# A change to a kernel

A Trainium2 kernel in raw Bass. Each change is traced through the code before it is run; then its result is given, and at the end why.

## The inputs

From the reference program:

~~~python
kernel_name = 'mk_macaron_d1_jaxref_r8_c119d0'
~~~

The reference program's inputs, by name, type and shape:

~~~text
L0_attn_hidden_states: float32 [4, 512, 256]
L0_attn_wq_a: float32 [256, 64]
L0_attn_q_a_norm_w: float32 [64]
L0_attn_wq_b: float32 [64, 2048]
L0_attn_wkv_a: float32 [256, 128]
L0_attn_kv_a_norm_w: float32 [64]
L0_attn_wkv_b: float32 [64, 2048]
L0_attn_wo: float32 [1024, 256]
L0_ffn_gate_kernel: float32 [256, 8]
L0_ffn_w0_kernel: float32 [8, 256, 512]
L0_ffn_w1_kernel: float32 [8, 256, 512]
L0_ffn_wo_kernel: float32 [8, 512, 256]
~~~

## The kernel

This version passes the check below. Parts that the changes do not touch are left out, as marked.

~~~python
import math
from contextlib import ExitStack, contextmanager
import numpy as np
import concourse.bass as bass
from concourse import mybir
F32 = mybir.dt.float32
F32R = mybir.dt.float32r
I32 = mybir.dt.int32
U32 = mybir.dt.uint32
ALU = mybir.AluOpType
ACT = mybir.ActivationFunctionType
AX = mybir.AxisListType
P = 128
B, S, D = 4, 512, 256
T = B * S
NT = T // P
GT = S // P
NG = NT // GT
KC = D // P
E, TOPK, MLP = 8, 2, 512
MC = MLP // P
# ... lines 22 to 26 left out
WEXP = 2 * KC * MLP + MC * D
WPIECE = WEXP // 3
NH, HD, ROPE = 16, 64, 64
# ... lines 30 to 32 left out
NPAIR = B * PAIRS
# ... lines 34 to 54 left out
C_HALF = C_STEP + NT
C_KCOS = C_HALF + NT
# ... lines 57 to 60 left out
def constants():
# ... lines 62 to 68 left out
    c[:, C_STEP:C_STEP + NT] = np.arange(NT) * P
    c[:, C_HALF:C_HALF + NT] = -0.5
# ... lines 71 to 75 left out
    ids = (np.arange(NT)[None, :] * P + np.arange(P)[:, None]).astype(np.int32)
# ... lines 77 to 88 left out
    def step(self, ins):
        ins.then_inc(self.sem, 1)
        self.done += 1
    def settle(self):
        self.eng.wait_ge(self.sem, self.it * self.per + self.done)
def build(nc, x_in, wq_a, qn_w, wq_b, wkv_a, kvn_w, wkv_b, wo, gate, w0, w1, wout, const, ids_in, out):
# ... lines 95 to 97 left out
    atd = nc.dram_tensor("attended_transposed", [B * PAIRS * P, S], F32, kind="Internal").ap()
    ctx = ExitStack()
    with ctx:
# ... lines 101 to 107 left out
        wraw = sb("expert_weights", [P, 2, WEXP])
        whi = sb("expert_weights_high", [P, 2 * WEXP], F32R)
        wlo = sb("expert_weights_low", [P, 2 * WEXP], F32R)
        parts = sb("split_rows_and_inner", [P, 2 * (3 * D + MLP)], F32R)
        cst = sb("constants", [P, C_ALL])
        ids = sb("token_ids", [P, NT], I32)
# ... lines 114 to 124 left out
        shared = sb("shared", [P, F32_SHARED + F32R_SHARED])
        split = nc.alloc_sbuf_tensor_at("shared_split", [P, F32R_SHARED], F32R, offset=shared_at + 4 * F32_SHARED)
# ... lines 127 to 141 left out
        def split_area(t, at, shape):
            n = int(np.prod(shape))
            names = "abcd"[:len(shape)]
            return t[:, at:at + n].rearrange(f"p ({' '.join(names)}) -> p {' '.join(names)}", **dict(zip(names, shape)))
# ... lines 146 to 148 left out
        minus_half = cst[:, C_HALF:C_HALF + NT]
# ... lines 150 to 153 left out
        mv = tiny([NT, 2])
        veps = tiny([NT])
        rstd = tiny([NT])
# ... lines 157 to 172 left out
        cnt = tiny([E])
        over = tiny([E, NT])
# ... lines 175 to 177 left out
        cnt_i = tiny([E], I32)
# ... lines 179 to 189 left out
        rvar = tiny([GT, 3])
        rrms = tiny([GT, 3])
# ... lines 192 to 195 left out
        xall = area(0, [NT, D])
        o = NT * D
# ... lines 198 to 212 left out
        kEh, kOh, cq = (split_area(whi, k * B * S, [B, S]) for k in range(3))
        kEl, kOl = (split_area(wlo, k * B * S, [B, S]) for k in range(2))
        vh, vl = (split_area(wlo, 2 * B * S + k * B * GT * HD, [B, GT, HD]) for k in range(2))
        m = F32_SHARED
        xnT = area(m, [KC, S])
        proj = area(m + 1024, [GT, 3 * HD])
        psq = area(m + 1792, [GT, 3 * HD])
        keys = area(m + 2560, [GT, 3 * HD])
        cqn = area(m + 3328, [GT, P])
        rt = [area(m + 3840 + k * GT * HALF, [GT, HALF]) for k in range(4)]
        prob = [area(k * S, [S]) for k in range(2)]
# ... lines 224 to 237 stand in the diff
        late = wraw[:, :, :].rearrange("p a n -> p (a n)")
        attl = [late[:, 0:PAIRS * S].rearrange("p (a n) -> p a n", a=PAIRS), area(F32_SHARED, [PAIRS, S])]
        x2group = [late[:, PAIRS * S + k * GT * D:PAIRS * S + (k + 1) * GT * D].rearrange("p (a n) -> p a n", a=GT)
                   for k in range(2)]
        xTr = [wvo[:, 0:KC * S // D, :].rearrange("p a n -> p (a n)").rearrange("p (c n) -> p c n", c=KC),
               area(F32_SHARED + PAIRS * S, [KC, S])]
        const_in, x_in_sem = sem("const_in"), sems("x_group_in", NG)
        attw_in, xd_copied = sem("attw_in"), sem("xd_copied")
        zrow_ready = sem("zrow_ready")
        own_v, own_a = sem("own_v"), sem("own_a")
        veps_ready, rstd_ready = sems("veps_ready", 3), sems("rstd_ready", 3)
# ... lines 249 to 255 left out
        carry_ready, counts_psum, tables_ready, tails_zeroed = sems("carry_ready", 2), sems("counts_psum", 2), sems("tables_ready", 2), sems("tails_zeroed", 2)
        slots_in = [sems(f"slots_in{f}_", 3) for f in range(2)]
        w_in, whi_ready, wlo_ready = sems("expert_in", 2), sems("expert_high", 2), sems("expert_low", 2)
# ... lines 259 to 269 left out
        proj_psum, proj_sb, var2_ready, rms_ready = sem("proj_psum"), sem("proj_sb"), sem("var2_ready"), sem("rms_ready")
        keys_ready, kT_psum = sem("keys_ready"), sem("kT_psum")
        k_high, k_low, v_split = sem("keys_high"), sem("keys_low"), sem("values_split")
# ... lines 273 to 275 left out
        qz_high, qz_low, rope_high, rope_low = sem("qz_high"), sem("qz_low"), sem("rope_high"), sem("rope_low")
# ... lines 277 to 310 left out
        def _(sp):
# ... lines 312 to 314 left out
            for g in range(NG):
                sp.dma_start(xall[:, g * GT:(g + 1) * GT, :],
# ... lines 317 to 325 left out
            def load_expert(f, e):
                to = wraw[:, bass.ds(e % 2, 1), :].rearrange("p a n -> p (a n)")
                for at, w, chunks, n in ((0, w0, KC, MLP), (KC * MLP, w1, KC, MLP), (2 * KC * MLP, wout, MC, D)):
                    sp.dma_start(to[:, at:at + chunks * n].rearrange("p (c n) -> p c n", c=chunks),
                                 w[bass.ds(e, 1)].rearrange("a (c p) n -> p (a c) n", p=P)).then_inc(w_in[f], 16)
            load_expert(0, 0)
            load_expert(0, 1)
            sp.dma_start(xd, x_in.rearrange("b s d -> (b s) d")).then_inc(xd_copied, 16)
            sp.wait_ge(zrow_ready, 2)
            for k in range(SPARE):
                at = E * REGION + k * P
                sp.dma_start(xs[at:at + P, :], zrow[:, :]).then_inc(tails_zeroed[0], 16)
            def moe(f):
                sp.wait_ge(tables_ready[f], 1)
                for e in range(E):
                    n = sp.value_load(cnt_i[0:1, e:e + 1], min_val=0, max_val=T)
                    sp.dma_start(xs[bass.ds(n + e * REGION, P), :], zrow[:, :]).then_inc(tails_zeroed[f], 16)
# ... lines 343 to 351 stand in the diff
                        sp.wait_ge(tag_sb[f], t - 2)
# ... lines 353 to 358 stand in the diff
                        load_rows(t + 2, (k + 2) % 3, not isinstance(i, int) or t > 0)
                    if is_first(i, k):
                        return
                    e = sp.value_load(load_tab[0:1, bass.ds(t, 1)], min_val=0, max_val=E - 2)
                    with sp.If(e > 0):
                        sp.wait_ge(wlo_ready[f], e * 3)
                        sp.wait_ge(w_in[f], e * 48 + 48)
                        load_expert(f, e + 1)
                expert_steps(sp, step)
                for v in range(3):
                    sp.wait_ge(added[f][v], 16 * TILES // 3)
            moe(0)
            for i in range(NG // 2):
                for u in range(2):
                    sp.wait_ge(xn_ready[1], i * 2)
                    sp.dma_start(xgroup[u], xd[bass.ds((i * 2 + u) * S, S), :]
                                 .rearrange("(t p) d -> p t d", p=P)).then_inc(x_in_sem[u], 16)
            def store(p, par, ready):
                at = sp.snap(p * P) if not isinstance(p, int) else p * P
                sp.wait_ge(att_ready, ready)
                sp.dma_start(atd[bass.ds(at, P), :], att[par]).then_inc(att_stored[par], 16)
            def spread(p, par):
                at = p if isinstance(p, int) else sp.snap(p)
                sp.wait_ge(invT_sb, p + 1)
                sp.dma_start(invd[bass.ds(at, 1), :].rearrange("a (k q) -> (a k) q", k=8), invT).then_inc(inv_stored, 16)
                sp.wait_ge(inv_stored, (p + 1) * 16)
                for hh in range(2):
                    sp.dma_start(inv[par][hh * HD:(hh + 1) * HD], invd[bass.ds(at, 1), hh * S:(hh + 1) * S].to_broadcast([HD, S])).then_inc(inv_in[par], 16)
# ... lines 387 to 415 left out
            for g in range(NG):
                sp.wait_ge(x2_ready, g * GT + GT)
                sp.dma_start(out[g].rearrange("(t p) d -> p t d", p=P), x2group[g % 2]).then_inc(out_stored[g % 2], 16)
                if g + 2 < NG:
                    load_attended(g + 2)
                    load_x(g + 2)
            for u in range(2):
                sp.wait_ge(out_stored[u], 16 * NG // 2)
            sp.wait_ge(xn_ready[2], NG)
            load_expert(1, 0)
            load_expert(1, 1)
            moe(1)
        @block.gpsimd
        def _(pool):
            nc.gpsimd.memset(zrow[:, 0:D + 1], 0.0).then_inc(zrow_ready, 1)
            nc.gpsimd.memset(zrow[:, D + 1:ROW].bitcast(I32), SKIP).then_inc(zrow_ready, 1)
            def root(n, at, count):
                nc.gpsimd.tensor_tensor(rstd[:, bass.ds(at, count)], veps[:, bass.ds(at, count)],
                                        minus_half[:, 0:count], ALU.pow).then_inc(rstd_ready[n], 1)
            def scatter(f, g):
# ... lines 436 to 438 left out
                for k in range(TOPK):
                    for j in range(GT):
                        nc.gpsimd.indirect_dma_start(
                            out=xs, out_offset=bass.IndirectOffsetOnAxis(ap=slot[u][:, k, j:j + 1], axis=0),
                            in_=rows[u][:, j, k, :], in_offset=None).then_inc(scattered[f][u], 16)
            def add_results(f, dst):
                def turn(i):
                    for v in range(3):
                        pool.wait_ge(y_sb[f], i * 3 + v + 1)
                        prev = (v - 1) % 3
                        pool.wait_ge(added[f][prev], (i + (v > 0)) * 16)
                        pool.sem_inc(add_due[f], 1)
                        nc.gpsimd.indirect_dma_start(
                            out=dst, out_offset=bass.IndirectOffsetOnAxis(
                                ap=tag[v][:, 1:2].bitcast(U32), axis=0),
                            in_=ysb[v], in_offset=None, bounds_check=T - 1, oob_is_err=False,
                            compute_op=ALU.add).then_inc(added[f][v], 16)
                turn(0)
# ... lines 457 to 483 stand in the diff
                if used is not None:
                    pool.wait_ge(qz_psum, used)
                nc.gpsimd.tensor_copy(wch, src).then_inc(wc_high, 1)
                pool.wait_ge(wc_high, p + 1)
                pool.sem_inc(wc_low_due, 1)
                nc.gpsimd.tensor_tensor(wcl, src, wch.bitcast(F32), ALU.subtract).then_inc(wcur_ready, 1)
            def load_values(p, par, used):
                if used is not None:
                    pool.wait_ge(o_psum, used)
                high, low = (src[:, bass.ds(p // PAIRS, 1), :, :] for src in (vh, vl))
                nc.gpsimd.tensor_copy(vcur[par][:, :, :, HD:2 * HD], high.to_broadcast([P, 2, GT, HD]))
                nc.gpsimd.tensor_copy(vcur[par][:, 0, :, :].rearrange("p t (n c) -> p t n c", n=3)[:, :, 0:3:2, :],
                                      low.rearrange("p a t n -> p t a n").to_broadcast([P, GT, 2, HD])).then_inc(vcur_ready, 1)
# ... lines 497 to 501 left out
            def rope_lower(p, par):
                for hh in range(2):
# ... lines 504 to 507 left out
                    nc.gpsimd.tensor_tensor(ql[par][hh][rows_], rope[rows_], qh[par][hh][rows_].bitcast(F32),
                                            ALU.subtract).then_inc(rope_low, 1)
                pool.wait_ge(rope_low, p * 2 + 2)
            def add_lower(p, par):
                pool.wait_ge(raw_sb, p * 2 + 2)
                pool.wait_ge(rawl_sb, p * 2 + 2)
                nc.gpsimd.tensor_tensor(raw[par], raw[par], rawl[par], ALU.add).then_inc(raw_added, 1)
            def multiply(p, par, fills, stored):
                if stored is not None:
                    pool.wait_ge(att_stored[par], stored)
                pool.wait_ge(inv_in[par], fills * 32)
                pool.wait_ge(raw_added, p + 1)
# ... lines 520 to 534 stand in the diff
            def pair(p, par, half):
                last = among(p, NPAIR - 1)
                if not last:
                    rope_sum(p + 1, True)
                if not among(p, 0, 1):
                    multiply(p - 2, par, half, None if among(p, 2, 3) else (half - 1) * 16)
                if not among(p, NPAIR - 2, NPAIR - 1):
                    load_weights(p + 2, p + 2)
                if not last:
                    rope_lower(p + 1, 1 - par)
                if not among(p, 0):
                    add_lower(p - 1, 1 - par)
                if not last:
                    load_values(p + 1, 1 - par, None if among(p, 0) else p * 4)
# ... lines 549 to 558 left out
            pool.wait_ge(veps_ready[2], 1)
            root(2, 0, GT)
            for g in range(NG):
                if g + 1 < NG:
                    pool.wait_ge(veps_ready[2], g + 2)
                    root(2, 0, GT)
                scatter(1, g)
            for u in range(2):
                pool.wait_ge(out_stored[u], 16 * NG // 2)
# ... lines 568 to 571 left out
        def _(act):
            own = Steps(act, own_a)
            def copy_rows(f, g):
                act.wait_ge(xn_ready[2 * f], g + 1)
                nc.scalar.copy(rows[g % 3][:, :, 1, 0:D], rows[g % 3][:, :, 0, 0:D]).then_inc(xn_copied[f], 1)
            def xt_out(n, g, dst, freed):
                act.wait_ge(xn_psum[n], g * 2 + 1)
                act.wait_ge(freed, g)
                nc.scalar.copy(dst[:, 0, :], bank[0][:, :]).then_inc(xn_sb0[n], 1)
# ... lines 581 to 585 left out
            for g in range(NG):
                if g + 1 < NG:
                    copy_rows(0, g + 1)
                choice_exp(0, g)
                if g + 1 < NG:
                    xt_out(0, g + 1, xTr[0], logits_psum[0])
            act.wait_ge(scattered[0][2], 16 * GT * TOPK)
            act.wait_ge(attw_in, 16 * 9)
            own.step(nc.scalar.activation(stage_q, stage_q, ACT.Copy, scale=norm_w[:, 0:1]))
            own.step(nc.scalar.activation(stage_kv, stage_kv, ACT.Copy, scale=norm_w[0:HD, 1:2]))
            own.settle()
            nc.scalar.mul(stage_q, stage_q, SCALE).then_inc(scaled_w, 1)
            for k, dst in enumerate((qnT, qnT, knT, knT, vT, vT)):
# ... lines 599 to 618 stand in the diff
                    nc.scalar.copy(xTh[:, v, :, :].rearrange("p c n -> p (c n)"), bank[0][:, 0:D]).then_inc(xth_sb[f], 1)
                def it_high(t):
                    act.wait_ge(it_psum[f], t + 1)
                    nc.scalar.copy(interTh[:, :, :].rearrange("p c n -> p (c n)"), bank[6][:, :]).then_inc(ith_sb[f], 1)
                def step(i, k):
                    t = i * 3 + k
                    if is_first(i, k):
                        xt_high(0, 0)
                    else:
                        e = act.value_load(split_tab[0:1, bass.ds(t, 1)], min_val=0, max_val=E - 1)
                        it_high(t - 1)
                        with act.If(e > 0):
                            act.wait_ge(w_in[f], e * 48 + 48)
                            split_high(f, e, 0)
                    act.wait_ge(h0_psum[f], t + 1)
                    nc.scalar.activation(gated, bank[4][:, :], ACT.Silu).then_inc(silu_ready[f], 1)
                    if not is_last(i, k):
                        xt_high(t + 1, (k + 1) % 3)
                    if not is_first(i, k):
                        with act.If(e > 0):
# ... lines 639 to 649 stand in the diff
            xt_out(1, 0, xnT, proj_psum)
            for g in range(NG):
                act.wait_ge(proj_psum, g + 1)
                act.wait_ge(keys_ready, g)
                nc.scalar.copy(proj[:, 0:2, :].rearrange("p t n -> p (t n)"), bank[2][:, 0:6 * HD]).then_inc(proj_sb, 1)
                if g + 1 < NG:
                    xt_out(1, g + 1, xnT, proj_psum)
                act.wait_ge(kT_psum, g + 1)
                nc.scalar.copy(kEh[:, g, :], bank[4][:, :]).then_inc(k_high, 1)
                nc.scalar.copy(kOh[:, g, :], bank[5][:, :]).then_inc(k_high, 1)
                nc.scalar.copy(cq[:, g, :], bank[6][:, :]).then_inc(k_high, 1)
# ... lines 661 to 667 left out
            def high_probs(p, k, first):
# ... lines 669 to 671 left out
                nc.scalar.copy(pTh[k // 2 % 2][:, :, (k % 2) * P:(k % 2 + 1) * P],
                               bank[4 + k % 2][:, :].rearrange("p (c n) -> p c n", c=GT)).then_inc(pT_high, 1)
            def queries_latent(p, par, hh):
                act.wait_ge(qz_psum, p + 1)
                rows_ = (slice(HD, P), slice(0, HD))[hh]
                nc.scalar.copy(qh[par][hh][rows_], bank[7][rows_, :]).then_inc(qz_high, 1)
            def queries_rope(p, par, hh):
                act.wait_ge(rope_ready, p + 1)
                rows_ = (slice(0, HD), slice(HD, P))[hh]
                nc.scalar.copy(qh[par][hh][rows_], rope[rows_]).then_inc(rope_high, 1)
            def take_output(p, par, hh):
# ... lines 683 to 686 left out
                nc.scalar.copy(raw[par][rows_], bank[6][rows_, :]).then_inc(raw_sb, 1)
            def take_inverse(p):
                act.wait_ge(invT_psum, p + 1)
                act.wait_ge(inv_stored, p * 16)
                nc.scalar.copy(invT, bank[7][0:8, 0:P]).then_inc(invT_sb, 1)
# ... lines 692 to 716 left out
            for g in range(NG):
# ... lines 718 to 722 left out
        def _(dve):
            own = Steps(dve, own_v)
            V = nc.vector
            def ln_stats(x, at, tiles, signal):
                for j in range(tiles):
                    own.step(V.bn_stats(stats[:, j, :], x[:, j, :]))
                own.settle()
                for j in range(tiles):
                    own.step(V.bn_aggr(mv[:, bass.ds(at + j, 1), :].rearrange("p a b -> p (a b)"), stats[:, j, :]))
                own.settle()
                ins = V.tensor_scalar(veps[:, bass.ds(at, tiles)],
                                      mv[:, bass.ds(at, tiles), 1:2].rearrange("p a b -> p (a b)"),
                                      LN_EPS, None, ALU.add)
                if signal is None:
                    own.step(ins)
                else:
                    ins.then_inc(signal, 1)
            def ln_rows(n, x, at, g, u):
                for j in range(GT):
                    ins = V.tensor_scalar(rows[u][:, j, 0, 0:D], x[:, j, :],
                                          mv[:, bass.ds(at + j, 1), 0:1].rearrange("p a b -> p (a b)"),
                                          rstd[:, bass.ds(at + j, 1)], ALU.subtract, ALU.mult)
# ... lines 745 to 751 left out
            def choose(f, g):
# ... lines 753 to 764 left out
                V.tensor_tensor(diff.unsqueeze(2), top[:, :, 1:2], top[:, :, 0:1], ALU.subtract).then_inc(diff_ready[f], 1)
# ... lines 766 to 779 left out
                for k in range(TOPK):
                    own.step(V.tensor_copy(rows[u][:, :, k, D + 1:ROW].bitcast(I32),
                                           ids[:, bass.ds(g * GT, GT)].unsqueeze(2)))
# ... lines 783 to 787 left out
                                         region_at.unsqueeze(1).to_broadcast([P, GT, E]), ALU.add))
                own.settle()
                V.tensor_tensor(carry, carry, msum, ALU.add).then_inc(carry_ready[f], 1)
                own.step(V.tensor_tensor(pl1, place, hot1, ALU.mult))
                own.step(V.tensor_tensor(pl2, place, hot2, ALU.mult))
                own.settle()
                own.step(V.tensor_reduce(slotf[:, 0, :], pl1, AX.X, ALU.add))
                own.step(V.tensor_reduce(slotf[:, 1, :], pl2, AX.X, ALU.add))
                own.settle()
                V.tensor_copy(slot[u], slotf).then_inc(slots_ready[f], 1)
            def tables(f):
# ... lines 799 to 805 stand in the diff
                own.step(V.tensor_reduce(ntile, over, AX.X, ALU.add))
                own.settle()
                own.step(V.tensor_scalar(ntile, ntile, 1.0, None, ALU.max))
                own.settle()
                own.step(V.tensor_tensor_scan(tend, ntile, zero8, 0.0, ALU.add, ALU.add))
                own.settle()
                own.step(V.tensor_tensor(ge_tab, cst[:, C_J:C_J + TILES].unsqueeze(2).to_broadcast([P, TILES, E]),
                                         tend.unsqueeze(1).to_broadcast([P, TILES, E]), ALU.is_ge))
                own.settle()
                own.step(V.tensor_reduce(texp, ge_tab, AX.X, ALU.add))
                own.settle()
# ... lines 817 to 820 left out
                own.step(V.tensor_tensor(tfirst, cst[:, C_J:C_J + TILES], tfirst, ALU.subtract))
# ... lines 822 to 829 left out
                own.step(V.tensor_tensor(fresh[:, 1:TILES], texp[:, 1:TILES], texp[:, 0:TILES - 1], ALU.subtract))
                for ahead, tab in ((1, split_tab), (2, load_tab)):
# ... lines 832 to 840 left out
                    else:
                        ins.then_inc(tables_ready[f], 1)
            def split_low(f, e, piece):
                par = e % 2
                dve.wait_ge(whi_ready[f], e * 3 + piece + 1)
                V.tensor_tensor(wlo[:, bass.ds(par * WEXP + piece * WPIECE, WPIECE)],
                                wraw[:, bass.ds(par, 1), piece * WPIECE:(piece + 1) * WPIECE].rearrange("p a n -> p (a n)"),
                                whi[:, bass.ds(par * WEXP + piece * WPIECE, WPIECE)].bitcast(F32),
                                ALU.subtract).then_inc(wlo_ready[f], 1)
            def moe(f):
                def xt_low(t, v):
                    dve.wait_ge(xth_sb[f], t + 1)
                    V.tensor_tensor(xTl[:, v, :, :].rearrange("p c n -> p (c n)"), bank[0][:, 0:D],
                                    xTh[:, v, :, :].rearrange("p c n -> p (c n)").bitcast(F32), ALU.subtract).then_inc(xt_sb[f], 1)
                def it_low(t):
                    dve.wait_ge(ith_sb[f], t + 1)
                    V.tensor_tensor(interTl[:, :, :].rearrange("p c n -> p (c n)"), bank[6][:, :],
                                    interTh[:, :, :].rearrange("p c n -> p (c n)").bitcast(F32), ALU.subtract).then_inc(it_sb[f], 1)
# ... lines 859 to 869 left out
                def step(i, k):
                    t = i * 3 + k
                    if is_first(i, k):
                        xt_low(0, 0)
                    else:
                        e = dve.value_load(split_tab[0:1, bass.ds(t, 1)], min_val=0, max_val=E - 1)
                        it_low(t - 1)
                    if not is_last(i, k):
                        xt_low(t + 1, (k + 1) % 3)
                    if not is_first(i, k):
                        with dve.If(e > 0):
                            split_low(f, e, 0)
                    multiply(t)
                    keep_tag(t, i, k)
                    if not is_first(i, k):
                        scale(t - 1, (k - 1) % 3)
                        with dve.If(e > 0):
                            split_low(f, e, 1)
                            split_low(f, e, 2)
# ... lines 889 to 912 stand in the diff
                find_slots(0, g)
            tables(0)
            dve.wait_ge(scattered[0][2], 16 * GT * TOPK)
            dve.wait_ge(scaled_w, 1)
            q_rope_w = stage_q.rearrange("p (a h n) -> p a h n", a=PAIRS, h=2)
            for two in range(2):
                src = q_rope_w[:, :, :, HD + two:2 * HD:2]
                for hh in range(2):
                    at = hh * HD
                    V.tensor_copy(wpair[:, :, 0, at + two * HALF:at + (two + 1) * HALF], src[:, :, hh, :])
                    last = V.tensor_scalar(wpair[:, :, 1, at + (1 - two) * HALF:at + (2 - two) * HALF], src[:, :, hh, :],
# ... lines 924 to 926 left out
            def norm_batch(g):
                dve.wait_ge(x_in_sem[g % 2], (g // 2 + 2) * 16)
                dve.wait_ge(xn_ready[1], g)
                ln_stats(xgroup[g % 2], 0, GT, veps_ready[1])
                dve.wait_ge(rstd_ready[1], g + 1)
                ln_rows(1, xgroup[g % 2], 0, g, g % 2)
            def squares(g):
                dve.wait_ge(proj_psum, g + 1)
                own.step(V.tensor_copy(proj[:, 2:4, :].rearrange("p t n -> p (t n)"), bank[3][:, 0:6 * HD]))
                own.settle()
                dve.wait_ge(proj_sb, g + 1)
                own.step(V.tensor_tensor(psq, proj, proj, ALU.mult))
                own.settle()
                own.step(V.tensor_reduce(ssq, psq.rearrange("p t (a n) -> p t a n", a=3), AX.X, ALU.add))
                own.settle()
                V.tensor_scalar(rvar, ssq, 1.0 / HD, RMS_EPS, ALU.mult, ALU.add).then_inc(var2_ready, 1)
            def make_keys(g):
                x1, x2 = proj[:, :, HD:2 * HD:2], proj[:, :, HD + 1:2 * HD:2]
                own.step(V.tensor_tensor(rt[0], x1, kcos, ALU.mult))
                own.step(V.tensor_tensor(rt[1], x2, ksin, ALU.mult))
# ... lines 947 to 953 stand in the diff
                dve.wait_ge(rms_ready, g + 1)
                r_kv = rrms[:, :, 0:1].to_broadcast([P, GT, HD])
                for k in range(2):
                    own.step(V.tensor_tensor(cqn[:, :, k * HD:(k + 1) * HD], proj[:, :, 2 * HD:3 * HD],
                                             rrms[:, :, 2:3].to_broadcast([P, GT, HD]), ALU.mult))
                V.tensor_tensor(keys[:, :, HD:2 * HD], proj[:, :, 0:HD], r_kv, ALU.mult).then_inc(keys_ready, 1)
            def lower_keys(g):
                for high, low, b in ((kEh, kEl, 4), (kOh, kOl, 5)):
                    dve.wait_ge(k_high, g * 3 + b - 3)
                    V.tensor_tensor(low[:, g, :], bank[b][:, :], high[:, g, :].bitcast(F32), ALU.subtract)
                dve.wait_ge(k_high, g * 3 + 3)
                V.tensor_tensor(cq[HD:P, g, :], bank[6][HD:P, :], cq[HD:P, g, :].bitcast(F32),
                                ALU.subtract).then_inc(k_low, 1)
            norm_batch(0)
            xt_out(1, 0, xnT)
            for g in range(NG):
                squares(g)
                if g + 1 < NG:
                    norm_batch(g + 1)
                make_keys(g)
                if g + 1 < NG:
# ... lines 975 to 988 left out
            def latent_lower(p, par, hh):
                rows_ = (slice(HD, P), slice(0, HD))[hh]
                dve.wait_ge(qz_high, p * 2 + 1 + hh)
                V.tensor_tensor(ql[par][hh][rows_], bank[7][rows_, :], qh[par][hh][rows_].bitcast(F32),
                                ALU.subtract).then_inc(qz_low, 1)
# ... lines 994 to 999 left out
            def low_probs(p, k):
                dve.wait_ge(pT_high, p * 8 + k + 1)
                at = slice((k % 2) * P, (k % 2 + 1) * P)
                V.tensor_tensor(pTl[k // 2 % 2][:, :, at], bank[4 + k % 2][:, :].rearrange("p (c n) -> p c n", c=GT),
                                pTh[k // 2 % 2][:, :, at].bitcast(F32), ALU.subtract).then_inc(pT_low, 1)
# ... lines 1005 to 1007 left out
            def pair(p, par):
                first, last = among(p, 0), among(p, NPAIR - 1)
                for k in range(8):
# ... lines 1011 to 1013 left out
                        take_output(p, par, 0)
                    if k in ((1, 2) if first else (0, 1)) and not last:
                        ropes(p + 1, k - (1 if first else 0), False)
                    if k in (3, 4) and not last and not first:
                        latent_lower(p + 1, 1 - par, k - 3)
                    if k == 5 and not first:
                        invert_sums(p - 1, 1 - par)
                    if not (last and k >= 6):
                        row_max(p * 8 + k + 2, k + 2)
                    low_probs(p, k)
                    if k in (3, 4) and first:
# ... lines 1025 to 1030 stand in the diff
            row_max(1, 1)
            head_pairs(dve, pair)
            invert_sums(NPAIR - 1, 1)
            take_output(NPAIR - 1, 1, 1)
            own.step(V.memset(carry, 0.0))
            own.settle()
            def second_route(g, part):
                if g >= 0:
                    if part == 0:
                        xt_out(2, g, xTr[1])
                    elif part == 1:
# ... lines 1042 to 1044 left out
            for g in range(NG):
# ... lines 1046 to 1054 left out
                ln_stats(x, 0, GT, veps_ready[2])
                dve.wait_ge(rstd_ready[2], g + 1)
                norm_rows(1, g, x)
            for part in range(3):
                second_route(NG - 1, part)
# ... lines 1060 to 1062 left out
        def _(pe):
# ... lines 1064 to 1089 left out
            def counts(f):
                pe.wait_ge(carry_ready[f], NG)
                mm(bank[3][:, 0:E], ones, carry, start=True, stop=True).then_inc(counts_psum[f], 1)
            def moe(f):
# ... lines 1094 to 1100 left out
                def product(b, xh, xl, at, first, last):
                    n = b.shape[1]
                    mm(b, xh, whi[:, bass.ds(at, n)], start=first, stop=False)
                    mm(b, xh, wlo[:, bass.ds(at, n)], start=False, stop=False)
                    return mm(b, xl, whi[:, bass.ds(at, n)], start=False, stop=last)
# ... lines 1106 to 1129 left out
                def expert_of(t):
                    return pe.value_load(exp_tab[0:1, bass.ds(t, 1)], min_val=0, max_val=E - 1)
                def step(i, k):
                    t = i * 3 + k
                    e = expert_of(t)
                    at = pe.snap((e % 2) * WEXP)
                    if not is_first(i, k):
                        before = pe.snap((expert_of(t - 1) % 2) * WEXP)
                        inner_transpose(t - 1)
                    pe.wait_ge(wlo_ready[f], e * 3 + 3)
                    hidden(t, k % 3, at, 0)
                    if not is_last(i, k):
                        xt(i, k + 1)
# ... lines 1143 to 1149 stand in the diff
                outer(TILES - 1, pe.snap((expert_of(TILES - 1) % 2) * WEXP))
            pe.wait_ge(const_in, 48)
            xn_transpose(0, 0)
            for g in range(NG):
                logits(0, g)
                if g + 1 < NG:
                    xn_transpose(0, g + 1)
# ... lines 1157 to 1163 stand in the diff
                at = HD if k == 2 else 0
                for h in range(NH):
                    last = tr(bank[2 * k + h // 8][0:HD, (h % 8) * HD:(h % 8 + 1) * HD], src[:, h, at:at + HD], ident[0:HD, 0:HD])
                    if h % 8 == 7:
                        last.then_inc(fold_psum, 1)
            pe.wait_ge(wt_sb, 6)
            for h in range(NH):
                for k in range(2):
                    last = mm(bank[6 + h // 8][k * HD:(k + 1) * HD, (h % 8) * HD:(h % 8 + 1) * HD], qnT[:, h, :], knT[:, h, :],
                              start=True, stop=True)
                if h % 8 == 7:
# ... lines 1175 to 1185 left out
            for g in range(NG):
# ... lines 1187 to 1194 left out
                if g + 1 < NG:
                    xn_transpose(1, g + 1)
                pe.wait_ge(keys_ready, g + 1)
                pe.wait_ge(k_low, g)
                for j in range(GT):
                    tr(bank[4][:, j * P:(j + 1) * P], keys[:, j, 0:P], ident)
                    tr(bank[5][:, j * P:(j + 1) * P], keys[:, j, HD:HD + P], ident)
# ... lines 1202 to 1205 left out
            def queries(p, part):
                src = flat(cq[:, bass.ds(p // PAIRS, 1), :])
# ... lines 1208 to 1218 left out
            def scores(p, par, k):
# ... lines 1220 to 1223 left out
                high, low = (flat(t[:, bass.ds(p // PAIRS, 1), :]) for t in ((kEh, kOh)[hh], (kEl, kOl)[hh]))
# ... lines 1225 to 1236 left out
            def attend(p, par, half, piece, first=False):
                hh, at = half // 2, slice((half % 2) * 2 * P, (half % 2 + 1) * 2 * P)
                if piece == 0:
# ... lines 1240 to 1246 left out
                for c in (2 * piece, 2 * piece + 1):
                    mm(bank[6][:, at], vcur[par][:, 0, c, cols], pTh[half % 2][:, c, :], start=(c == 0), stop=False)
                    last = mm(bank[6][:, at], vcur[par][:, 1, c, cols], pTl[half % 2][:, c, :], start=False, stop=(c == GT - 1))
                if piece == 1:
# ... lines 1251 to 1254 left out
            def pair(p, par):
                first, last = among(p, 0), among(p, NPAIR - 1)
                for k in range(8):
# ... lines 1258 to 1263 left out
                        attend(p, par, k // 2 - 1, k % 2, first)
                    elif not first:
                        attend(p - 1, 1 - par, 3, k)
                    if first and k < 2:
                        queries(1, k)
                    if k in ((2,) if first else (0, 1)) and not last:
                        queries(p + 1, 2 if first else k + 1)
                    if k == 5 and not first:
                        if not last:
                            pe.wait_ge(qz_low, p * 2 + 4)
                        inverse_transpose(p - 1, 1 - par)
# ... lines 1275 to 1281 stand in the diff
            scores(0, 0, 1)
            head_pairs(pe, pair)
            pe.wait_ge(invT_sb, NPAIR - 1)
            inverse_transpose(NPAIR - 1, 1)
            for piece in range(2):
                attend(NPAIR - 1, 1, 3, piece)
            def second_route(g, part):
                if g >= 0:
                    if part == 0:
                        xn_transpose(2, g)
                    elif part == 1:
# ... lines 1293 to 1295 left out
            for g in range(NG):
# ... lines 1297 to 1308 left out
            for part in range(3):
                second_route(NG - 1, part)
# ... lines 1311 to 1315 left out
def kernel(**inputs):
# ... lines 1317 to 1323 left out
    out = nc.dram_tensor("out", (B, S, D), F32, kind="ExternalOutput").ap()
# ... lines 1325 to 1327 left out
~~~

## The check

Each version is built for the chip and then run in the instruction-level simulator with its race detector on. The run must end, and the outputs must be finite and agree with the reference within bounds. A version can fail by a data race, a semaphore race, a deadlock, NaN or inf, wrong values, a read of memory that it has not written, or a refusal by the build. The simulator fills memory that was never written with NaN and refuses most reads of bytes that still belong to an earlier tile.

## Change 1, to the kernel above

~~~diff
--- before.py
+++ after.py
@@ -224,14 +224,15 @@
         ropeA, ropeB, rope = (area((2 + k) * S, [S]) for k in range(3))
         raw, rawl, inv, att = ([area((5 + 2 * n + k) * S, [S]) for k in range(2)] for n in range(4))
         invT = area(13 * S, [P], 8)
-        vcur = [split_area(split, par * 2 * GT * 3 * HD, [2, GT, 3 * HD]) for par in range(2)]
-        o = 4 * GT * 3 * HD
+        o = 0
         qh, ql = ([[split_area(split, o + (4 * k + 2 * par + hh) * S, [S]) for hh in range(2)] for par in range(2)]
                   for k in range(2))
         o += 8 * S
         pTh = [split_area(split, o + k * GT * 2 * P, [GT, 2 * P]) for k in range(2)]
         pTl = [split_area(parts, k * GT * 2 * P, [GT, 2 * P]) for k in range(2)]
         o += 2 * GT * 2 * P
+        vcur = [split_area(split, o + par * 2 * GT * 3 * HD, [2, GT, 3 * HD]) for par in range(2)]
+        o += 4 * GT * 3 * HD
         wch, wcl = (split_area(split, o + k * 3 * P, [3, P]) for k in range(2))
         xTh, xTl = (split_area(parts, k * 3 * D, [3, KC, P]) for k in range(2))
         interTh, interTl = (split_area(parts, 6 * D + k * MLP, [MC, P]) for k in range(2))
@@ -343,9 +344,7 @@
                 sp.wait_ge(tails_zeroed[f], 16 * (E if f else E + SPARE))
                 for u in range(3):
                     sp.wait_ge(scattered[f][u], 16 * GT * TOPK * ((NG + 2 - u) // 3))
-                sp.wait_ge(wlo_ready[f], 3)
-                sp.wait_ge(w_in[f], 2 * 48)
-                load_expert(f, 2)
+                sp.wait_ge(tables_ready[f], 2)
                 def load_rows(t, v, again):
                     at = sp.value_load(row_tab[0:1, bass.ds(t, 1)], min_val=0, max_val=E * REGION + (SPARE - 1) * P)
                     if again:
@@ -353,6 +352,9 @@
                     sp.dma_start(xslot[v], xs[bass.ds(at, P), :]).then_inc(slots_in[f][v], 16)
                 load_rows(0, 0, False)
                 load_rows(1, 1, False)
+                sp.wait_ge(wlo_ready[f], 3)
+                sp.wait_ge(w_in[f], 2 * 48)
+                load_expert(f, 2)
                 def step(i, k):
                     t = i * 3 + k
                     if not isinstance(i, int) or t < TILES - 2:
@@ -457,27 +459,13 @@
                 with pool.Fori(1, TILES // 3) as i:
                     turn(i)
             pool.wait_ge(const_in, 48)
-            pool.wait_ge(veps_ready[0], 1)
-            root(0, 0, NT)
+            for g in range(NG):
+                pool.wait_ge(veps_ready[0], g + 1)
+                root(0, g * GT, GT)
             for g in range(NG):
                 scatter(0, g)
             pool.wait_ge(xd_copied, 16)
             add_results(0, xd)
-            for g in range(NG):
-                if g == 0:
-                    pool.wait_ge(veps_ready[1], 1)
-                    root(1, 0, GT)
-                pool.wait_ge(var2_ready, g + 1)
-                nc.gpsimd.tensor_tensor(rrms, rvar, minus_half[:, 0:GT * 3].rearrange("p (a b) -> p a b", a=GT),
-                                        ALU.pow).then_inc(rms_ready, 1)
-                if g + 1 < NG:
-                    pool.wait_ge(veps_ready[1], g + 2)
-                    root(1, 0, GT)
-                pool.wait_ge(keys_ready, g + 1)
-                nc.gpsimd.tensor_copy(vh[:, g, :, :], keys[:, :, HD:2 * HD]).then_inc(v_split, 1)
-                pool.wait_ge(v_split, g * 2 + 1)
-                nc.gpsimd.tensor_tensor(vl[:, g, :, :], keys[:, :, HD:2 * HD], vh[:, g, :, :].bitcast(F32),
-                                        ALU.subtract).then_inc(v_split, 1)
             def load_weights(p, used):
                 a = p % PAIRS if isinstance(p, int) else pool.snap(p % PAIRS)
                 src = wpair[:, bass.ds(a, 1), :, :].rearrange("p a s n -> p (a s) n")
@@ -520,15 +508,30 @@
                 nc.gpsimd.tensor_tensor(att[par], raw[par], inv[par], ALU.mult).then_inc(att_ready, 1)
             pool.wait_ge(folded_w, 2)
             pool.wait_ge(wa_ready, 1)
-            pool.wait_ge(k_low, B)
-            pool.wait_ge(v_split, B * 2)
             for par in range(2):
                 for at in (0, 2 * HD):
                     last = nc.gpsimd.tensor_copy(vcur[par][:, 1, :, at:at + HD],
                                                  zrow[:, 0:HD].unsqueeze(1).to_broadcast([P, GT, HD]))
             last.then_inc(v_split, 1)
             load_weights(0, None)
-            load_values(0, 0, None)
+            for g in range(NG):
+                if g == 0:
+                    pool.wait_ge(veps_ready[1], 1)
+                    root(1, 0, GT)
+                pool.wait_ge(var2_ready, g + 1)
+                nc.gpsimd.tensor_tensor(rrms, rvar, minus_half[:, 0:GT * 3].rearrange("p (a b) -> p a b", a=GT),
+                                        ALU.pow).then_inc(rms_ready, 1)
+                if g + 1 < NG:
+                    pool.wait_ge(veps_ready[1], g + 2)
+                    root(1, 0, GT)
+                pool.wait_ge(keys_ready, g + 1)
+                nc.gpsimd.tensor_copy(vh[:, g, :, :], keys[:, :, HD:2 * HD]).then_inc(v_split, 1)
+                pool.wait_ge(v_split, g * 2 + 2)
+                nc.gpsimd.tensor_tensor(vl[:, g, :, :], keys[:, :, HD:2 * HD], vh[:, g, :, :].bitcast(F32),
+                                        ALU.subtract).then_inc(v_split, 1)
+                if g == 0:
+                    pool.wait_ge(v_split, 3)
+                    load_values(0, 0, None)
             load_weights(1, 1)
             rope_sum(0, False)
             rope_lower(0, 0)
@@ -599,20 +602,23 @@
                 act.wait_ge(fold_psum, k + 1)
                 nc.scalar.copy(dst[:, (k % 2) * 8:(k % 2) * 8 + 8, :].rearrange("p h n -> p (h n)"),
                                bank[k][0:HD, :]).then_inc(wt_sb, 1)
+            def split_high(f, e, piece):
+                par = e % 2
+                nc.scalar.copy(whi[:, bass.ds(par * WEXP + piece * WPIECE, WPIECE)],
+                               wraw[:, bass.ds(par, 1), piece * WPIECE:(piece + 1) * WPIECE]
+                               .rearrange("p a n -> p (a n)")).then_inc(whi_ready[f], 1)
+            act.wait_ge(w_in[0], 48 * 2)
             for k in range(2):
                 act.wait_ge(fold_psum, 6 + k + 1)
                 src = bank[6 + k][:, :].rearrange("p (a h n) -> p a h n", a=4, h=2)
                 for hh in range(2):
                     last = nc.scalar.copy(wpair[:, 4 * k:4 * k + 4, 2, (1 - hh) * HD:(2 - hh) * HD], src[:, :, hh, :])
                 last.then_inc(folded_w, 1)
+                split_high(0, 0, k)
             for k in range(4):
                 act.wait_ge(fold_psum, 8 + k + 1)
                 nc.scalar.copy(wvo[:, 2 * k:2 * k + 2, :].rearrange("p a n -> p (a n)"), bank[k][:, :]).then_inc(folded_w, 1)
-            def split_high(f, e, piece):
-                par = e % 2
-                nc.scalar.copy(whi[:, bass.ds(par * WEXP + piece * WPIECE, WPIECE)],
-                               wraw[:, bass.ds(par, 1), piece * WPIECE:(piece + 1) * WPIECE]
-                               .rearrange("p a n -> p (a n)")).then_inc(whi_ready[f], 1)
+                split_high(0, (2 + k) // 3, (2 + k) % 3)
             def moe(f):
                 def xt_high(t, v):
                     act.wait_ge(xt_psum[f], t + 1)
@@ -639,11 +645,11 @@
                             split_high(f, e, 1)
                             act.wait_ge(y_psum[f], t)
                             split_high(f, e, 2)
-                for e in range(2):
+                for e in range(0 if f == 0 else 2):
                     act.wait_ge(w_in[f], 48 * 2)
                     for piece in range(3):
                         split_high(f, e, piece)
-                act.wait_ge(tables_ready[f], 1)
+                act.wait_ge(tables_ready[f], 2)
                 expert_steps(act, step)
                 it_high(TILES - 1)
             moe(0)
@@ -799,7 +805,7 @@
                 dve.wait_ge(counts_psum[f], 1)
                 own.step(V.tensor_copy(cnt, bank[3][:, 0:E]))
                 own.settle()
-                own.step(V.tensor_copy(cnt_i, cnt))
+                V.tensor_copy(cnt_i, cnt).then_inc(tables_ready[f], 1)
                 own.step(V.tensor_tensor(over, cnt.unsqueeze(2).to_broadcast([P, E, NT]),
                                          cst[:, C_STEP:C_STEP + NT].unsqueeze(1).to_broadcast([P, E, NT]), ALU.is_gt))
                 own.settle()
@@ -889,24 +895,29 @@
                 for e in range(2):
                     for piece in range(3):
                         split_low(f, e, piece)
-                dve.wait_ge(tables_ready[f], 1)
+                dve.wait_ge(tables_ready[f], 2)
                 expert_steps(dve, step)
                 it_low(TILES - 1)
                 scale(TILES - 1, (TILES - 1) % 3)
             own.step(V.memset(carry, 0.0))
             own.step(V.memset(zero8, 0.0))
             dve.wait_ge(const_in, 48)
-            for g in range(NG):
+            def first_stats(g):
                 dve.wait_ge(x_in_sem[g], 16)
-                ln_stats(xall[:, g * GT:(g + 1) * GT, :], g * GT, GT, veps_ready[0] if g == NG - 1 else None)
-            dve.wait_ge(rstd_ready[0], 1)
+                ln_stats(xall[:, g * GT:(g + 1) * GT, :], g * GT, GT, veps_ready[0])
             def norm_first(g):
+                dve.wait_ge(rstd_ready[0], g + 1)
                 norm_rows(0, g, xall[:, g * GT:(g + 1) * GT, :])
+            first_stats(0)
+            first_stats(1)
             norm_first(0)
+            first_stats(2)
             xt_out(0, 0, xTr[0])
             for g in range(NG):
                 if g + 1 < NG:
                     norm_first(g + 1)
+                if g == 0:
+                    first_stats(3)
                 choose(0, g)
                 if g + 1 < NG:
                     xt_out(0, g + 1, xTr[0])
@@ -947,7 +958,7 @@
                 own.step(V.tensor_tensor(rt[2], x2, kcos, ALU.mult))
                 own.step(V.tensor_tensor(rt[3], x1, ksin, ALU.mult))
                 own.settle()
-                dve.wait_ge(v_split, g * 2)
+                dve.wait_ge(v_split, g * 2 + 1)
                 for at in (0, 2 * HD):
                     own.step(V.tensor_tensor(keys[:, :, at:at + HALF], rt[0], rt[1], ALU.subtract))
                     own.step(V.tensor_tensor(keys[:, :, at + HALF:at + HD], rt[2], rt[3], ALU.add))
@@ -1025,6 +1036,7 @@
                         latent_lower(p + 1, 1 - par, k - 3)
             ropes(0, 0, True)
             ropes(0, 1, True)
+            dve.wait_ge(v_split, B * 2 + 1)
             latent_lower(0, 0, 0)
             latent_lower(0, 0, 1)
             row_max(0, 0)
@@ -1143,7 +1155,7 @@
                     hidden(t, k % 3, at, 1)
                     if not is_first(i, k):
                         outer(t - 1, before)
-                pe.wait_ge(tables_ready[f], 1)
+                pe.wait_ge(tables_ready[f], 2)
                 xt(0, 0)
                 expert_steps(pe, step)
                 inner_transpose(TILES - 1)
@@ -1157,7 +1169,7 @@
                 ranks(0, g)
             counts(0)
             pe.wait_ge(scaled_w, 1)
-            pe.wait_ge(tables_ready[0], 1)
+            pe.wait_ge(tables_ready[0], 2)
             wq_h = stage_q.rearrange("p (h n) -> p h n", h=NH)
             wkv_h = stage_kv.rearrange("p (h n) -> p h n", h=NH)
             for k, src in enumerate((wq_h[0:HD], wkv_h, wkv_h)):
@@ -1275,7 +1287,7 @@
                     if k == 7 and not among(p, NPAIR - 2, NPAIR - 1):
                         queries(p + 2, 0)
             pe.wait_ge(k_low, B)
-            pe.wait_ge(v_split, B * 2 + 1)
+            pe.wait_ge(v_split, 1)
             for part in range(3):
                 queries(0, part)
             scores(0, 0, 0)
~~~

### Trace

1. Hunks, in order.
   - Layout: `vcur` moves inside `split`; `qh`, `ql` and `pTh` move down.
   - SP moe: `tables_ready` 2 is waited before the row loads; `load_expert(f, 2)` comes after them.
   - Pool: `root(0, ...)` runs per group.
   - Pool: the key loop moves behind the `vcur` zeroing and `load_weights(0)`; `load_values(0, 0, None)` goes inside it at g == 0; the waits on `k_low` and `v_split` B*2 go.
   - ACT: `split_high` for f = 0 moves into the fold loops; `tables_ready` 1 becomes 2.
   - DVE: `cnt_i` increments `tables_ready`; waits become 2; statistics run per group; `make_keys` waits g*2+1; there is a new wait on B*2+1.
   - PE: two `tables_ready` waits become 2; `v_split` B*2+1 becomes 1.

2. Layout in floats from the start of `split`. The key-phase f32 names on the same bytes are `xnT` 0..1024, `proj` 1024..1792, `psq` 1792..2560, `keys` 2560..3328, `cqn` 3328..3840, `rt` 3840..4352. Before: `vcur` 0..3072, `qh` 3072..5120, `ql` 5120..7168, `pTh` 7168..9216, `wch` 9216. After: `qh` 0..2048, `ql` 2048..4096, `pTh` 4096..6144, `vcur` 6144..9216, `wch` again 9216. The total is unchanged. `vcur` now meets none of the key-phase names, so it can be written during the key loop. `ql` now covers `keys`.

3. Can `ql` be written while Pool still reads `keys`? `ql[0]` is 2048..3072. DVE writes it in `latent_lower(0, 0, 0)`, now behind `dve.wait_ge(v_split, B * 2 + 1)`, i.e. 9. The increments are one for the zeros, then two per group: 1+8 = 9. The ninth is the `vl` subtraction of g = 3, the last reader of `keys`. Pool's own `rope_lower(0, 0)` follows that subtraction on the same queue, on the same partitions per core. The Trainium skill, GPSIMD page, warns only of reads of partitions that a different core wrote, and does not say that an overwrite is safe; each core here overwrites only what it has itself read. It also runs after the chain DVE ropes, `rope_sum`, ACT's `rope_high` in the names printed. PE's reads of `keys` precede `k_low` 4, after which DVE issues `ropes`. Closed.

4. Does ACT overwrite something live through `qh`? `qh[0]` covers `xnT`. `queries_latent` waits `qz_psum`, which PE raises after `pe.wait_ge(k_low, B)`; the last projection is earlier still. `queries_rope` waits `rope_ready`, behind DVE's `proj_psum` 4. `qh[1]` covers `proj` and 256 floats of `psq`; their last uses by DVE precede `k_low` 4. `ql[1]` is 3072..4096: rest of `keys`, `cqn`, part of `rt`; its writes belong to pair 1, after the 9. `pTh` at 4096 meets `rt[2]`, `rt[3]`, dead by then.

5. Late phase: `attl[1]` is 0..4096, now all `qh`/`ql`; before it was `vcur` and two `qh`. The load's wait is left out. The old `vcur` needed a wait that covers the last `attend`, and PE reads `qh`/`ql` earlier in its queue than that `attend`, so such a wait covers them too. `xTr[1]` at 4096..5120 now lies on `pTh[0]`; it is written after `xn_psum[2]`, a PE transpose issued after the last `attend`. Closed.

6. `v_split` by hand. Zeros: 1. g = 0: DVE waits 1, writes `keys`; Pool copies `vh` (2), waits 2, subtracts (3); then waits 3 and `load_values` reads batch 0 of `vh`, `vl`. g = 1: DVE waits 3, Pool waits 4, ends at 5. g = 3: DVE waits 7, Pool waits 8, ends at 9. Could DVE's wait for 1 be met by `vh`? That copy waits `keys_ready` 1, which follows the DVE wait, so no. PE waits 1 for the zeros only; `vcur_ready` carries the values. `load_values` writes HD:2*HD of both halves and the outer columns of half 0; the zeros are outer columns of half 1. No overlap.

7. Can the moved Pool block deadlock? It waits `folded_w` 2, raised by ACT before moe(0), and `wa_ready` 1. The increment of `wa_ready` is left out; the `last =` of the `wpair` loop just above lines 924 to 926 is a DVE instruction without a printed signal, ahead of `norm_batch(0)`, so nothing printed puts it behind the key loop. `load_weights(0, None)` waits only its own `wc_high`. `load_weights(1, 1)` waits `qz_psum` 1; PE needs `k_low` 4, reached because the key loop is now ahead of it. No cycle.

8. What else lies at 6144..9984 of `split` when the zeros and `wch` are written earlier? Pool has passed `y_sb[0]` for every tile, so moe compute is done; only the final `added` DMA, reading `ysb[2]` and its tag, can be in flight. SP's xgroup loads and `rows` follow. The placement of `ysb`, `xgroup` and `rows` is in lines left out. This stays open and is not decided here.

9. `tables_ready`. DVE increments at `cnt_i`, then once at the last table (earlier waiters for 1 were valid only if that was the sole increment). SP waits 1, reads `cnt_i`; then 2 before `row_tab`. ACT, DVE and both PE waits read 2. Does dropping `cnt_i` from `own` disturb a count? `step` adds to `done` and the semaphore together, and `over` reads `cnt`, settled before. Only SP reads `cnt_i` in the printed lines. Closed.

10. SP order: `load_rows` 0 and 1 need no `wlo_ready`. Then `wlo_ready` 3 comes from DVE's split, independent of rows. `load_expert(f, 2)` overwrites half 0 of `wraw`, behind pieces 1 to 3. `w_in` 96 is full before the third load. Fine.

11. First statistics. DVE: stats 0, 1 (veps 1, 2), `norm_first(0)` waits rstd 1, stats 2, `norm_first(1)`, stats 3, then `choose(0, 0)`. Pool needs veps 4 before `scatter(0, 0)`; stats 3 comes before anything needing a scatter. Pool reads `veps[0:4]` while DVE writes 4:8: disjoint. `norm_first(3)` waits rstd 4. The `stats` reuse is behind each `settle`. The column base in `norm_rows` is left out, and was needed by the old whole-array form too.

12. ACT splits: fold k = 0, 1 do (0,0), (0,1); the four folds give (2+k)//3, (2+k)%3 = (0,2), (1,0), (1,1), (1,2). Six increments in the order `split_low` expects: e*3+piece+1 = 1..6. `range(0)` avoids repeats for f = 0; f = 1 keeps both experts. `w_in[0]` 96 is waited first, `def split_high` stands above its use, and SP issued those loads early. Whether `qnT`, `knT`, `vT` or `wvo` share bytes with `whi` is in left-out lines. PE still reads `qnT` during the first piece, so this is the second unseen point. The printed names on `whi` (`kEh`, `kOh`, `cq`) belong to the later phase.

13. Weighing: every printed count closes, and no cycle appears. The riskiest new access is the write of `ql` over `keys`, closed by `dve.wait_ge(v_split, B * 2 + 1)` for DVE and by queue order for Pool. What remains is unseen placement: `ysb`/`xgroup` against `vcur`, and fold buffers against `whi`; either would give a data race. The forecast is a pass.

Verdict before the run: it passes the check (chance of passing: 77 in 100).

### Result

The version passed the check.

## Why change 1 passed

A near version failed with a data race:

~~~text
RaceCondition: Single-core race (core 0)
WRITE(shared_split_49) without proper synchronization with prior op READ(shared) which is Pool instruction #106, but this WRITE is only synchronized with Pool instructions through #104.
Prior Instruction I-1888 :  PL TensorTensor wait:S[values_split]>=8 out=[dt.float32r@expert_weights_low_set+5888:[[6144, 128], [1, 256]]] in=[dt.float32@shared_set+9408:[[16768, 128], [192, 4], [1, 64]], dt.float32@expert_weights_low_set+4864:[[6144, 128], [1, 256]]] op=AluOpType.subtract  update:S[values_split]++1
[cut]
~~~

From that version to this one:

~~~diff
--- before.py
+++ after.py
@@ -1037,4 +1037,5 @@
             ropes(0, 0, True)
             ropes(0, 1, True)
+            dve.wait_ge(v_split, B * 2 + 1)
             latent_lower(0, 0, 0)
             latent_lower(0, 0, 1)
~~~

The easiest break is the new layout. `qh` and `ql` now begin at float 0 of `split`, so `ql[0][1]` is floats 2560 to 3072, on top of `keys` at 2560 to 3328.

Pool still reads `keys` for `vl` of g = 3. DVE writes `ql[0][1]` in `latent_lower(0, 0, 1)`. The `qz_high` wait there follows PE's queries, and PE now waits only `v_split` 1. Nothing else printed ties this write to the last `vl` subtraction.

The line that orders it is `dve.wait_ge(v_split, B * 2 + 1)`. The zeros give 1 and the four groups give 8, so value 9 is the increment of that last subtraction.

The near version lacks only this line. Its message names the Pool subtract that waits `S[values_split]>=8`, reads rows of stride 192 and adds 1. That is `vl` for g = 3. It says the write is synchronized with Pool only through #104, while the read is #106. The writer is not named; it is likely `latent_lower(0, 0, 1)`.

The rule, that a write over bytes another engine reads needs a wait on that read's completion, comes from the message and the skill's account of independent engines.

On a chip. No chip run of this version is shown, and a pass in the simulator leaves that open.

The trace in hindsight. The forecast was right. Step 3 decided it, with step 6 for the count of 9.

Step 3 is false in "each core here overwrites only what it has itself read". Cores count from the operand's start partition, so a `rope_lower` write that starts at `HD` gives partitions 64 to 79 to core 0, while core 4 read `keys` there. What orders them is `pool.wait_ge(wc_high, p + 1)` inside `load_weights(1, 1)`: that copy completes only after every core has finished the subtraction.

Step 3 also ties the overlap to `latent_lower(0, 0, 0)`; that call writes 2048 to 2560, which misses `keys`. Step 13 repeats the false ground when it calls the Pool write closed "by queue order"; queue order alone does not hold one core back for another.

Steps 5, 7, 8 and 12 rested partly on left-out lines. The pass settles their placement and deadlock doubts for the simulator only.

To carry over. When a scratch layout is reshuffled and a reading loop is moved later on one engine, find for each new overlap the last reader on every engine, and check that the writer is ordered behind that reader's completion, by a wait (on that reader's own increment or, if the reader is a compute instruction and not a DMA, on that of a later compute instruction of its engine) or an explicit drain.
